# A change to a kernel

A Trainium2 kernel in raw Bass for eight cores. Each change is traced through the code before it is run; then its result is given, and at the end why.

## The inputs

From the reference program:

~~~python
kernel_name = 'mk_prb_d1_jaxref_1024_0112c8'
def setup_inputs(seed: int = 0):
    np.random.seed(seed)
    _w = jnp.asarray
    def _L0_attn_setup():
        import jax, jax.numpy as jnp
        import numpy as np
        B, T = (4, 2048)
        D_MODEL = 1024
        N_HEADS = 8
        HEAD_DIM = 256
        KV_LRANK = 64
        def _orthogonalize_per_head(w):
            chunks = w.reshape(N_HEADS, HEAD_DIM, D_MODEL)
            def ns(m):
                A = m @ m.T
                Bm = 1.5 * jnp.eye(HEAD_DIM, dtype=m.dtype) - 0.5 * A
                return Bm @ m
            return jax.vmap(ns)(chunks).reshape(w.shape)
        key = jax.random.key(seed)
        ks = jax.random.split(key, 6)
        def lin(k, out_dim, in_dim):
            bound = 1.0 / np.sqrt(in_dim)
            return jax.random.uniform(k, (out_dim, in_dim), jnp.float32, -bound, bound)
        Wq = _orthogonalize_per_head(lin(ks[0], N_HEADS * HEAD_DIM, D_MODEL))
        return {'x': jax.random.normal(ks[1], (B, T, D_MODEL), jnp.float32), 'Wq': Wq, 'Wkv_down': lin(ks[2], KV_LRANK, D_MODEL), 'Wk_up': lin(ks[3], N_HEADS * HEAD_DIM, KV_LRANK), 'Wv_up': lin(ks[4], N_HEADS * HEAD_DIM, KV_LRANK), 'Wo': lin(ks[5], D_MODEL, N_HEADS * HEAD_DIM)}
    _L0_attn_in = _L0_attn_setup()
    def _L0_ffn_setup():
        import jax, jax.numpy as jnp
        import numpy as np
        BLOCK = 16
        _GRID = jnp.array([0.0, 0.5, 1.0, 1.5, 2.0, 3.0, 4.0, 6.0], dtype=jnp.float32)
        _MID = jnp.array([0.25, 0.75, 1.25, 1.75, 2.5, 3.5, 5.0], dtype=jnp.float32)
        def fp4_quant_dequant(x):
            shape = x.shape
            xb = x.reshape(shape[:-1] + (shape[-1] // BLOCK, BLOCK))
            scale = jnp.max(jnp.abs(xb), axis=-1, keepdims=True) / 6.0
            scale = jnp.maximum(scale, jnp.float32(1e-12))
            xn = xb / scale
            idx = jnp.searchsorted(_MID, jnp.abs(xn))
            q = _GRID[idx] * jnp.sign(xn) * scale
            return q.reshape(shape)
        def fp4_linear(x, w):
            xq = fp4_quant_dequant(x)
            wq = fp4_quant_dequant(w)
            return jnp.einsum('bsk,nk->bsn', xq, wq)
        key = jax.random.key(seed)
        k1, k2, k3, k4 = jax.random.split(key, 4)
        H, I = (1024, 2816)
        x = jax.random.normal(k1, (4, 4096, H), dtype=jnp.float32)
        w_gate = jax.random.normal(k2, (I, H), dtype=jnp.float32) * 0.02
        w_up = jax.random.normal(k3, (I, H), dtype=jnp.float32) * 0.02
        w_down = jax.random.normal(k4, (H, I), dtype=jnp.float32) * 0.02
        return {'x': x, 'w_gate': w_gate, 'w_up': w_up, 'w_down': w_down}
    _L0_ffn_in = _L0_ffn_setup()
    _d = {
        "L0_attn_x": _L0_attn_in["x"],
        "L0_attn_Wq": _L0_attn_in["Wq"],
        "L0_attn_Wkv_down": _L0_attn_in["Wkv_down"],
        "L0_attn_Wk_up": _L0_attn_in["Wk_up"],
        "L0_attn_Wv_up": _L0_attn_in["Wv_up"],
        "L0_attn_Wo": _L0_attn_in["Wo"],
        "L0_ffn_w_gate": _L0_ffn_in["w_gate"],
        "L0_ffn_w_up": _L0_ffn_in["w_up"],
        "L0_ffn_w_down": _L0_ffn_in["w_down"],
    }
    _x0 = _d["L0_attn_x"]
    _d["L0_attn_x"] = jax.random.normal(jax.random.fold_in(jax.random.key(seed), 1), (4, 4096, 1024), dtype=_x0.dtype)
    del _x0
    return _d
~~~

## The kernel

This version passes the check below. Parts that the changes do not touch are left out, as marked.

~~~python
import numpy as np
import contextlib
import concourse.bass as bass
import concourse.mybir as mybir
from concourse.bass_utils import run_bass_kernel_spmd
F32 = mybir.dt.float32
BF16 = mybir.dt.bfloat16
AF = mybir.ActivationFunctionType
ALU = mybir.AluOpType
AX = mybir.AxisListType
D = 1024
TC = 2048
TB = 4096
NH, HD = 8, 256
DQ = NH * HD
LR = 64
IF = 2816
KC = D // 128
SCALE = 1.0 / 16.0
BOUND2 = (SCALE * 1.02) ** 2
GRID = 2.0 ** 19
SIX = 6.0 * GRID
KADD = 12.5 * 2.0 ** 38
SHRINK = 1.0 - 2.0 ** -22
HCH = [(0, 512), (512, 512), (1024, 512), (1536, 512), (2048, 512), (2560, 256)]
HGR = [(0, 1024), (1024, 1024), (2048, 768)]
ORD = [0, 1, 2, 3, 4, 5, 6, 7, 8, 9, 10, 11, 12, 13, 14, 15]
VO_AT = {4: 0, 5: 1, 6: 2, 7: 3}
LOADS = [("x", 0), ("x", 1), ("x", 2), ("x", 3), ("w", 0), ("w", 1), ("x", 4), ("x", 5), ("w", 2), ("w", 3),
         ("x", 6), ("x", 7), ("w", 4), ("w", 5), ("w", 6), ("w", 7)] + [("x", p) for p in range(8, 16)]
LOAD_OF = {v: m for m, v in enumerate(LOADS)}
JOBS = """T0 T1 K0 T2 T3 W0 K1 Q00 T4 Q01 T5 K2 W1 Q02 Q10 T6 Q11 Q12 T7 W2 K3 Q20 Q03 Q13 W3 Q21 T8 Q22 Q23 T9
          Q30 T10 K4 Q31 T11 Q32 T12 K5 Q33 T13 T14 K6 K7 T15 K8""".split()
KCH = [(512 * c, 512) for c in range(7)] + [(3584, 256), (3840, 256)]
KBANK = [6, 7, 6, 7, 6, 7, 6, 7, 7]
KLAST = [0, 1, 2, 3, 4, 5, 6, 8]
QGROUPS = [["Q00"], ["Q01"], ["Q02", "Q10"], ["Q11"], ["Q12", "Q20"], ["Q03", "Q13", "Q21"], ["Q22"],
           ["Q23", "Q30"], ["Q31"], ["Q32"], ["Q33"]]
QGROUP_OF = {q: g for g, qs in enumerate(QGROUPS) for q in qs}
UNITS = [("g", i, 0, D) for i in range(22)] + [("u", i, 0, D) for i in range(22)]
K_GU = len(UNITS)
UNITS += [("x", t, 0, D) for t in ORD[:2]]
K_D = len(UNITS)
UNITS += [("d", i, c0, cl) for i in range(8) for c0, cl in HGR]
KF = len(UNITS)
for _i in range(16):
    if _i >= 1 and _i + 1 < 16:
        UNITS.append(("x", ORD[_i + 1], 0, D))
    UNITS += [("h", _i, c0, cl) for c0, cl in HGR]
NU = len(UNITS)
UNIT_OF = {u[:3]: k for k, u in enumerate(UNITS)}
EARLY = UNIT_OF[("h", 1, 0)]
EVENTS = [(it, c) for it in range(16) for c in range(32)]
NE = len(EVENTS)
def mains_before(job):
    return sum({"K": 1, "Q": 1, "W": 2}.get(b[0], 0) for b in JOBS[:JOBS.index(job)])
def norms_before(job):
    return sum(1 for b in JOBS[:JOBS.index(job)] if b[0] in "KQ")
def norms_of(job):
    return norms_before(job) + 1
def att_units(it):
    return range(KF * it // 16, KF * (it + 1) // 16)
def loads_before(k):
    return sum(1 for m in range(k % 3, k, 3) if UNITS[m][0] != "h")
def tokens_upto(k):
    return sum(1 for m in range(k + 1) if UNITS[m][0] == "x")
def at_once(k):
    return k == NU - 1 or (UNITS[k][:1] == ("h",) and UNITS[k][2] == HGR[2][0] and UNITS[k + 1][0] == "h")
class Count:
    def __init__(self):
        self.n = 0
    def up(self):
        self.n += 1
        return self.n
def build_program():
    nc = bass.Bass("TRN2", target_bir_lowering=False, dynamic_dma_scratch_size=8192)
    x_tok = nc.dram_tensor("x_tok", [16, 128, 2, D], F32, kind="ExternalInput").ap()
    Wq = nc.dram_tensor("Wq", [8, 128, 2, D], F32, kind="ExternalInput").ap()
    WkvT2 = nc.dram_tensor("WkvT2", [128, KC * 2 * LR], F32, kind="ExternalInput").ap()
    Wku = nc.dram_tensor("Wku", [128, 16 * LR], F32, kind="ExternalInput").ap()
    Wvu = nc.dram_tensor("Wvu", [128, 16 * LR], F32, kind="ExternalInput").ap()
    WoT = nc.dram_tensor("WoT", [4, 128, 4, D], F32, kind="ExternalInput").ap()
    Wg = nc.dram_tensor("Wg", [IF, D], F32, kind="ExternalInput").ap()
    Wu = nc.dram_tensor("Wu", [IF, D], F32, kind="ExternalInput").ap()
    Wd = nc.dram_tensor("Wd", [D, IF], F32, kind="ExternalInput").ap()
    constD = nc.dram_tensor("constD", [128, 168], F32, kind="ExternalInput").ap()
    o_out = nc.dram_tensor("o_out", [TC, D], F32, kind="ExternalOutput").ap()
    xq_scr = nc.dram_tensor("xq_scr", [TC, D], BF16, kind="Internal").ap()
    sums_scr = nc.dram_tensor("sums_scr", [16, 1024], F32, kind="Internal").ap()
    rcp_scr = nc.dram_tensor("rcp_scr", [16, 1024], F32, kind="Internal").ap()
    es = contextlib.ExitStack()
    def sem(name):
        return es.enter_context(nc.semaphore(name))
    def sems(name, n):
        return [sem(f"{name}{i}") for i in range(n)]
    def at(name, shape, dt, off):
        return nc.alloc_sbuf_tensor_at(name, shape, dt, offset=off)
    R0 = 8448
    WgT = at("WgT", [128, KC, IF], BF16, R0)
    WuT = at("WuT", [128, KC, IF], BF16, R0 + 45056)
    xnT = at("xnT", [128, KC, TB], BF16, R0)
    R1 = R0 + 90112
    xr = [at(f"xr{i}", [128, 2, D], F32, R0 + 65536 + 8192 * i if i < 3 else R1 + 8192 * (i - 3)) for i in range(7)]
    WdT = at("WdT", [128, 22, D], BF16, R1)
    WoB = at("WoB", [128, 16, D], BF16, R1)
    Wku_b = at("Wku_b", [128, 16 * LR], BF16, R1 + 32768)
    Wvu_b = at("Wvu_b", [128, 16, LR], BF16, R1 + 32768)
    Wab = at("Wab", [128, 4, KC, 128], BF16, R1 + 34816)
    Wkv_b = at("Wkv_b", [128, KC * 128], BF16, R1 + 43008)
    R2 = R1 + 45056
    latT2 = at("latT2", [128, TB], BF16, R2)
    latN = at("latN", [128, 32 * 128], BF16, R2 + 8192)
    hqT = [at(f"hqT{i}", [128, 22, 128], BF16, R2 + 5632 * i) for i in range(2)]
    gs = [at(f"gs{i}", [128, 512], F32, R2 + 11264 + 2048 * i) for i in range(2)]
    R3 = R2 + 16640
    qT = at("qT", [128, 4, TC], BF16, R3)
    Wvo = at("Wvo", [128, 4, D], BF16, R3 + 16384)
    R4 = R3 + 26624
    Wq_b = [at("Wq_b0", [128, 4, D], BF16, R3 + 16384), at("Wq_b1", [128, 4, D], BF16, R3 + 59392 + 1472)]
    win = [at(f"win{i}", [128, D], F32, R4 + 4096 * i) for i in range(3)]
    Mb = [at("Mb0", [128, D], BF16, R4 + 12288), at("Mb1", [128, D], BF16, R3 + 24576)]
    wqo = [at(f"wqo{i}", [128, D], BF16, R4 + 14336 + 2048 * i) for i in range(2)]
    P = [at(f"P{i}", [128, D], BF16, R4 + 18432 + 2048 * i) for i in range(4)]
    xnb = [at(f"xnb{i}", [128, D], BF16, R4 + 18432 + 2048 * i) for i in range(4)]
    xo = [at(f"xo{i}", [128, D], F32, R4 + 18432 + 4096 * i) for i in range(2)]
    sraw = at("sraw", [128, 512], F32, R4 + 26624)
    hqo = wqo + [at("hqo2", [128, D], BF16, R4 + 28672)]
    st = [at(f"st{i}", [128, 2, 2, 6], F32, R4 + 26624 + 96 * i) for i in range(2)]
    mv = at("mv", [128, 32, 2], F32, R4 + 26816)
    sd = at("sd", [128, 32], F32, R4 + 27072)
    km = at("km", [128, 8], F32, R4 + 27200)
# ... lines 132 to 148 left out
    rstd = at("rstd", [128, 32], F32, R5 + 64)
    nmr = at("nmr", [128, 32], F32, R5 + 192)
    bm2 = at("bm2", [128, 64, 2], F32, R5 + 320)
    bmgs = [at(f"bmg{i}", [128, 64], F32, (R5 + 832, R5 + 1088, R5 + 1536)[i]) for i in range(3)]
    rcp = at("rcp", [128, 64], F32, R2 + 16384)
    rs = at("rs", [128, 2, 8], F32, R5 + 1344)
    rrs = at("rrs", [128, 2, 8], F32, R5 + 1408)
    ps = es.enter_context(nc.psum_tensor("ps", [128, 8, 512], F32))
    psT = ps.bitcast(BF16)
    d_const, d_wkv, d_wku, d_wvu = [sem(n) for n in ("d_const", "d_wkv", "d_wku", "d_wvu")]
    d_x = sems("d_x", 7)
    d_xl, d_sl = sem("d_xl"), sem("d_sl")
    d_latn = sems("d_latn", 8)
    s_cast, s_wcast, s_qmax, s_kmax = [sem(n) for n in ("cast", "wcast", "qmax", "kmax")]
    d_woj = sems("d_woj", 4)
    d_win = sems("d_win", 3)
    d_qo = sems("d_qo", 2)
    d_ho = sems("d_ho", 3)
    d_sum, d_rs, d_rcp, d_rbc = [sem(n) for n in ("d_sum", "d_rs", "d_rcp", "d_rbc")]
    d_xqT = sems("d_xqT", 2)
    d_xo = sems("d_xo", 2)
    d_st = sems("d_st", 2)
    s_prep, s_con, s_mv, s_sd, s_nm, s_rs, s_apply, s_tr, s_trev = [
        sem(n) for n in ("prep", "con", "mv", "sd", "nm", "rs", "apply", "tr", "trev")]
    s_main, s_mainev, s_wab, s_wabev, s_sq, s_nrm = [
        sem(n) for n in ("main", "mainev", "wab", "wabev", "sq", "nrm")]
    s_b2, s_bs, s_diag, s_bb, s_negb = [sem(n) for n in ("b2", "bs", "diag", "bb", "negb")]
    s_sco, s_exp, s_av, s_sev, s_rec, s_ctx, s_vo, s_voev = [
        sem(n) for n in ("sco", "exp", "av", "sev", "rec", "ctx", "vo", "voev")]
    s_dv, s_w, s_mp, s_ma, s_q, s_f, s_xn = [sem(n) for n in ("dv", "w", "mp", "ma", "q", "f", "xn")]
    s_bm, s_cl = sem("bm"), sem("cl")
    s_gu, s_sil, s_h, s_dn, s_out = [sem(n) for n in ("gu", "sil", "h", "dn", "out")]
    def tokens(t):
        return x_tok[t // 2, :, t % 2, :]
    def pair_landed(p):
        m = LOAD_OF[("x", p)]
        return d_x[m % 7], 16 * (m // 7 + 1)
    def unit_rows(k):
        kind, i, c0, cl = UNITS[k]
        if kind == "x":
            return tokens(i)
        return {"g": Wg, "u": Wu, "d": Wd}[kind][i * 128:(i + 1) * 128, c0:c0 + cl]
    def out_of(k):
        if k < KF:
            return wqo[k % 2], d_qo[k % 2], 16 * (k // 2)
        return hqo[(k - KF) % 3], d_ho[(k - KF) % 3], 16 * ((k - KF) // 3)
    def bmg(k):
        return bmgs[k % 3]
    N_MAIN = 9 + 16 + 8
    with nc.Block() as blk:
        @blk.sync
        def _(e):
            def load_part(m):
                kind, i = LOADS[m]
                if m >= 7:
                    before, b = LOADS[m - 7]
                    if before == "w":
                        e.wait_ge(s_cast, b + 1)
                    else:
                        e.wait_ge(s_apply, 2 * b + 2)
                if kind == "w":
                    e.dma_start(out=xr[m % 7][:, :, :], in_=Wq[i]).then_inc(d_x[m % 7], 16)
                elif i < 15:
                    e.dma_start(out=xr[m % 7][:, :, :], in_=x_tok[i]).then_inc(d_x[m % 7], 16)
                else:
                    e.dma_start(out=xr[m % 7][:, 0, :], in_=tokens(30)).then_inc(d_x[m % 7], 16)
                    e.dma_start(out=xr[m % 7][:, 1, :], in_=tokens(31)).then_inc(d_xl, 16)
            def load(k):
                if k > 2:
                    e.wait_ge(s_q, k - 2)
                e.dma_start(out=win[k % 3][:, 0:UNITS[k][3]], in_=unit_rows(k)).then_inc(d_win[k % 3], 16)
            def put(k):
                kind, i, c0, cl = UNITS[k]
                e.wait_ge(s_f, k + 1)
                buf, done, _ = out_of(k)
                if kind == "x":
                    e.dma_start(out=xq_scr[i * 128:(i + 1) * 128, :], in_=buf[:, :]).then_inc(done, 16)
                    return
                if kind == "g":
                    dst = WgT[:, :, i * 128:(i + 1) * 128]
                elif kind == "u":
                    dst = WuT[:, :, i * 128:(i + 1) * 128]
                elif kind == "d":
                    dst = WdT[:, c0 // 128:(c0 + cl) // 128, i * 128:(i + 1) * 128]
                else:
                    dst = hqT[i % 2][:, c0 // 128:(c0 + cl) // 128, :]
                e.dma_start(out=dst, in_=buf[:, 0:cl], transpose=True).then_inc(done, 16)
            def lat_transpose(c):
                e.wait_ge(s_mainev, mains_before(f"K{KLAST[c]}") + 1)
                e.dma_start(out=latN[:, c * 512:(c + 1) * 512].rearrange("p (k m) -> p k m", m=128)[:, :, 64:128],
                            in_=latT2[0:64, c * 512:(c + 1) * 512], transpose=True).then_inc(d_latn[c], 16)
            def load_xqT(i):
                t = ORD[i]
                _, done, before = out_of(UNIT_OF[("x", t, 0)])
                e.wait_ge(done, before + 16)
                e.dma_start(out=xqT[i % 2][:, :, :], in_=xq_scr[t * 128:(t + 1) * 128, :], transpose=True).then_inc(d_xqT[i % 2], 16)
            e.dma_start(out=const[:], in_=constD).then_inc(d_const, 16)
            for m in range(len(LOADS)):
                load_part(m)
                if m == 1:
                    e.dma_start(out=win[1][:, :], in_=WkvT2).then_inc(d_wkv, 16)
                    e.dma_start(out=win[2][:, :], in_=Wku).then_inc(d_wku, 16)
                if m == 20:
                    lat_transpose(0)
                if m == 21:
                    lat_transpose(1)
            e.wait_ge(s_wcast, 2)
            for k in range(3):
                load(k)
            for c in range(2, 8):
                lat_transpose(c)
            for k in range(KF):
                if k == 0:
                    e.wait_ge(s_main, N_MAIN)
                if k == K_D:
                    e.wait_ge(s_vo, 4)
                if k == K_D + 2:
                    load_xqT(0)
                if k + 3 < KF:
                    load(k + 3)
                put(k)
            e.wait_ge(d_sum, 32 * 16)
            load_xqT(1)
            e.wait_ge(s_av, 512)
            for k in range(KF, NU):
                kind, i, c0, _ = UNITS[k]
                if kind == "h" and c0 == 0 and i >= 2:
                    e.wait_ge(s_dn, i - 1)
                if kind == "h" and c0 == 0 and k + 3 < NU and UNITS[k + 3][0] == "x":
                    load(k + 3)
                put(k)
                if kind == "x":
                    e.wait_ge(s_gu, 6 * (ORD.index(i) - 1))
                    load_xqT(ORD.index(i))
            e.wait_ge(s_out, 17)
            e.dma_start(out=o_out[ORD[15] * 128:(ORD[15] + 1) * 128, 512:1024], in_=xo[1][:, 512:1024]).then_inc(d_sl, 16)
            e.wait_ge(d_sl, 16)
        @blk.gpsimd
        def _(e):
            e.memset(powr[:, 0:2], -0.5).then_inc(s_prep, 1)
            e.memset(powr[:, 2:4], 0.5).then_inc(s_prep, 1)
            e.memset(ones[:], 1.0).then_inc(s_prep, 1)
            e.memset(selk[:], 0.5).then_inc(s_prep, 1)
            e.memset(bm2[:, :, 1], 6e-12).then_inc(s_prep, 1)
            e.memset(latN[:].rearrange("p (k m) -> p k m", m=128)[:, :, 0:64], 1.0).then_inc(s_prep, 1)
            def rescale(k):
                F = UNITS[k][3]
                NB = F // 16
# ... lines 297 to 304 left out
            def normal(k, src):
                c = UNITS[k][1]
                e.tensor_scalar(out=win[k % 3][:, :], in0=src, scalar1=nmr[:, c:c + 1], scalar2=rstd[:, c:c + 1],
                                op0=ALU.add, op1=ALU.mult).then_inc(s_xn, 1)
            e.wait_ge(s_prep, 6)
            def inverse_deviation(n, c0, cl):
                c = slice(c0, c0 + cl)
                e.wait_ge(s_mv, c0 + cl)
                e.tensor_scalar(out=sd[:, c], in0=mv[:, c, 1], scalar1=1e-5, scalar2=1.0, op0=ALU.add,
                                op1=ALU.mult).then_inc(s_sd, 1)
                e.wait_ge(s_sd, n + 1)
                e.tensor_tensor(out=rstd[:, c], in0=sd[:, c], in1=powr[:, 0:cl], op=ALU.pow).then_inc(s_rs, 1)
                e.wait_ge(s_rs, n + 1)
            def apply(t):
                if t >= 4:
                    e.wait_ge(s_tr, t - 3)
                e.tensor_scalar(out=xnb[t % 4][:, :], in0=xr[LOAD_OF[("x", t // 2)] % 7][:, t % 2, :],
                                scalar1=mv[:, t, 0:1], scalar2=rstd[:, t:t + 1], op0=ALU.subtract,
                                op1=ALU.mult).then_inc(s_apply, 1)
# ... lines 324 to 335 left out
            def load_wo(n):
                j, h = n // 2, 2 * (n % 2)
                e.dma_start(out=WoB[:, 4 * j + h:4 * j + h + 2, :], in_=WoT[j, :, h:h + 2, :]).then_inc(d_woj[j], 16)
            def sums_out(it):
                e.wait_ge(s_sev, it + 1)
                for a in range(2):
                    e.dma_start(out=sums_scr[it:it + 1, a * 512:(a + 1) * 512],
                                in_=sraw[64 * a:64 * a + 1, :]).then_inc(d_sum, 16)
            def sums_spread(it):
                e.wait_ge(d_sum, 32 * (it + 1))
                e.dma_start(out=rs[:, it % 2, :],
                            in_=sums_scr[it:it + 1, :].rearrange("o (p f) -> (o p) f", p=128)).then_inc(d_rs, 16)
            def inverse_out(it):
                e.wait_ge(s_rec, it + 1)
                e.dma_start(out=rcp_scr[it:it + 1, :].rearrange("o (p f) -> (o p) f", p=128),
                            in_=rrs[:, it % 2, :]).then_inc(d_rcp, 16)
            def inverse_spread(it):
                e.wait_ge(d_rcp, 16 * (it + 1))
                if it >= 1:
                    e.wait_ge(s_ctx, it)
                e.dma_start(out=rbc[0:64, :], in_=rcp_scr[it:it + 1, 0:512].broadcast_to([64, 512])).then_inc(d_rbc, 16)
                e.dma_start(out=rbc[64:128, :], in_=rcp_scr[it:it + 1, 512:1024].broadcast_to([64, 512])).then_inc(d_rbc, 16)
            def square(k):
                cl = UNITS[k][3]
                e.wait_ge(s_w, k + 1)
                if k >= 2:
                    e.wait_ge(s_f, k - 1)
                e.tensor_tensor(out=Mb[k % 2][:, 0:cl], in0=win[k % 3][:, 0:cl], in1=win[k % 3][:, 0:cl],
                                op=ALU.mult).then_inc(s_mp, 1)
            def clamp(k):
                NB = UNITS[k][3] // 16
                if k >= 3:
                    e.wait_ge(s_f, k - 2)
                e.wait_ge(s_bm, k)
                e.tensor_scalar(out=bmg(k)[:, 0:NB], in0=bm2[:, 0:NB, 0], scalar1=6e-12, scalar2=1.0, op0=ALU.max,
                                op1=ALU.mult).then_inc(s_cl, 1)
            PIECES = {(0, 0): 0, (0, 1): 1, (0, 2): 2, (0, 3): 3, (1, 2): 4, (1, 3): 5, (2, 2): 6, (2, 3): 7}
            e.wait_ge(s_main, N_MAIN)
            e.dma_start(out=Wvu_b[:].rearrange("p c l -> p (c l)"), in_=Wvu).then_inc(d_wvu, 16)
            for it in range(16):
                for step, k in enumerate(att_units(it)):
                    if k > 0:
                        clamp(k)
                    if (it, step) in PIECES:
                        load_wo(PIECES[(it, step)])
                    if it >= 1 and step == 0:
                        sums_out(it - 1)
                    if it >= 1 and step == 1:
                        sums_spread(it - 1)
                        inverse_out(it - 1)
                    if it >= 1 and step == 2:
                        inverse_spread(it - 1)
                    if UNITS[k + 1][0] == "x":
                        e.wait_ge(d_win[(k + 1) % 3], 16 * (loads_before(k + 1) + 1))
                        normal(k + 1, win[(k + 1) % 3][:, :])
                    square(k)
            sums_out(15)
            sums_spread(15)
            inverse_out(15)
            inverse_spread(15)
            e.wait_ge(s_av, 512)
            def load_xo(i):
                if i >= 2:
                    e.wait_ge(d_st[i % 2], 16 * (i // 2))
                e.dma_start(out=xo[i % 2][:, :], in_=tokens(ORD[i])).then_inc(d_xo[i % 2], 16)
            def store(i):
                t = ORD[i]
                e.wait_ge(s_out, i + 1)
                e.dma_start(out=o_out[t * 128:(t + 1) * 128, :], in_=xo[i % 2][:, :]).then_inc(d_st[i % 2], 16)
            load_xo(0)
            load_xo(1)
            for k in (KF - 2, KF - 1):
                e.wait_ge(out_of(k)[1], out_of(k)[2] + 16)
            for k in range(KF, NU):
                kind, i, c0, _ = UNITS[k]
                if k == KF + 2:
                    e.wait_ge(s_ctx, 16)
                if not at_once(k):
                    e.wait_ge(s_w, k + 2)
                rescale(k)
                if kind == "h" and c0 == 0 and i >= 2:
                    store(i - 2)
                if kind == "h" and c0 == HGR[1][0] and i >= 2:
                    load_xo(i)
                if kind == "h" and c0 == 0 and k + 3 < NU and UNITS[k + 3][0] == "x":
                    e.wait_ge(d_win[k % 3], 16 * (loads_before(k + 3) + 1))
                    normal(k + 3, win[k % 3][:, :])
            store(14)
            e.wait_ge(s_out, 16)
            e.dma_start(out=o_out[ORD[15] * 128:(ORD[15] + 1) * 128, 0:512], in_=xo[1][:, 0:512]).then_inc(d_st[1], 16)
            e.wait_ge(d_st[0], 128)
            e.wait_ge(d_st[1], 128)
        @blk.tensor
        def _(e):
            def transposes(p):
                for t in (2 * p, 2 * p + 1):
                    e.wait_ge(s_apply, t + 1)
                    if t >= 2:
                        e.wait_ge(s_trev, t - 1)
                    for c in range(KC):
                        mm = e.transpose(psT[:, 2 + t % 2, c * 128:(c + 1) * 128],
                                         xnb[t % 4][:, c * 128:(c + 1) * 128], ident[:, :])
                    mm.then_inc(s_tr, 1)
            def norm(job):
                r = norms_before(job)
                e.wait_ge(s_sq, r + 1)
                if job[0] == "K":
# ... lines 443 to 447 left out
                    e.matmul(ps[:, KBANK[ci], s0:s0 + cl], selk[:, :], sq[r % 2][:, 0:cl],
                             start=True, stop=True).then_inc(s_nrm, 1)
                else:
                    j, g = int(job[1]), QGROUP_OF[job]
                    if g >= 2:
# ... lines 453 to 455 left out
            def main(job, w, c0, cl):
                n = mains_before(job)
                if n >= 2:
                    e.wait_ge(s_mainev, n - 1)
                for kc in range(KC):
                    mm = e.matmul(ps[:, n % 2, 0:cl], w(kc), xnT[:, kc, c0:c0 + cl],
                                  start=(kc == 0), stop=(kc == KC - 1))
                mm.then_inc(s_main, 1)
            def wab(job):
                n, j = mains_before(job), int(job[1])
# ... lines 466 to 468 left out
                for half in range(2):
                    if n + half >= 2:
                        e.wait_ge(s_mainev, n + half - 1)
                    for kc in range(4 * half, 4 * half + 4):
                        for a in range(2):
                            m0 = (kc % 4) * 128 + a * 64
                            for c in range(2):
                                hc = 4 * j + 2 * a + c
                                mm = e.matmul(ps[:, (n + half) % 2, m0:m0 + 64],
                                              Wq_b[j % 2][:, 2 * a + c, kc * 128:(kc + 1) * 128], Wku_b[:, hc * 64:hc * 64 + 64],
                                              start=(c == 0), stop=(c == 1))
                    mm.then_inc(s_main, 1)
            e.wait_ge(s_prep, 6)
            e.wait_ge(s_con, 4)
            def keep_running(n):
                for _ in range(n):
                    e.matmul(ps[:, 7, 0:128], selk[:, :], ident[:, :], start=True, stop=True)
            IDLE = {"T0": 64, "T1": 16, "K0": 16}
            last = None
            for job in JOBS:
# ... lines 489 to 505 left out
                if last is not None:
                    norm(last)
                last = job if job[0] in "KQ" else None
            norm(last)
            def scores(ev):
                it, c = EVENTS[ev]
                qc, j = it // 4, it % 4
                for a in range(2):
                    r = slice(64 * a, 64 * a + 64)
                    mm = e.matmul(ps[:, 2 * (ev % 2) + a, :], latT2[r, c * 128:(c + 1) * 128],
                                  qT[r, j, qc * 512:(qc + 1) * 512], start=True, stop=True)
                mm.then_inc(s_sco, 1)
            def wvo(it, n, m):
                j, b = VO_AT[it], 4 + 2 * ((it + 1) % 2)
                if n == 0 and m == 0:
                    e.wait_ge(d_wvu, 16)
                    e.wait_ge(d_woj[j], 32)
                    e.wait_ge(s_ctx, it)
                for h in range(2):
                    hc = (2 * j + h) * 2 + m
                    mm = e.matmul(ps[h * 64:(h + 1) * 64, b + n, :], Wvu_b[:, hc, :],
                                  WoB[:, hc, n * 512:(n + 1) * 512], start=(m == 0), stop=(m == 1))
                if n == 1 and m == 1:
                    mm.then_inc(s_vo, 1)
            def context(ev):
                it, c = EVENTS[ev]
                if c == 0 and it >= 2:
                    e.wait_ge(s_ctx, it - 1)
                if c == 0 and it - 1 in VO_AT:
                    e.wait_ge(s_voev, VO_AT[it - 1] + 1)
                if it == 0 and c % 4 == 0:
                    e.wait_ge(d_latn[c // 4], 16)
                b = 4 + 2 * (it % 2)
                for n, w0 in enumerate((c * 128 + 64, c * 128)):
                    for a in range(2):
                        mm = e.matmul(ps[64 * a:64 * a + 64, b + n, :], latN[:, w0:w0 + 64],
                                      P[(32 * it + c) % 4][:, a * 512:(a + 1) * 512], start=(c == 0), stop=(c == 31))
                mm.then_inc(s_av, 1)
            e.wait_ge(s_mainev, N_MAIN)
            scores(0)
            scores(1)
            e.wait_ge(s_diag, 1)
            e.matmul(ps[:, 6, 0:8], ones[:, :], diag[:, :], start=True, stop=True).then_inc(s_bb, 1)
            for ev in range(2, NE + 2):
                e.wait_ge(s_exp, ev - 1)
                if ev < NE:
                    scores(ev)
                context(ev - 2)
                it, c = EVENTS[ev - 2]
                if it in VO_AT and 27 <= c < 31:
                    wvo(it, (c - 27) // 2, (c - 27) % 2)
            def gate_up(t):
                e.wait_ge(d_xqT[t % 2], 16 * (t // 2 + 1))
                for ci, (c0, cl) in enumerate(HCH):
                    cg = 6 * t + ci
                    if cg == 2:
                        e.wait_ge(s_ctx, 15)
                    if cg >= 3:
                        e.wait_ge(s_h, cg - 2)
                    b = 2 * (cg % 3)
                    for kc in range(KC):
                        e.matmul(ps[:, b, 0:cl], xqT[t % 2][:, kc, :], WgT[:, kc, c0:c0 + cl],
                                 start=(kc == 0), stop=(kc == KC - 1))
                    for kc in range(KC):
                        mm = e.matmul(ps[:, b + 1, 0:cl], xqT[t % 2][:, kc, :], WuT[:, kc, c0:c0 + cl],
                                      start=(kc == 0), stop=(kc == KC - 1))
                    mm.then_inc(s_gu, 1)
            def down(i):
                t = ORD[i]
                if i == 0:
                    e.wait_ge(s_ctx, 16)
                if i >= 1:
                    e.wait_ge(s_out, i)
                for j in range(4):
                    for n in range(2):
                        e.matmul(ps[:, 6 + n, :], qT[:, j, t * 128:(t + 1) * 128],
                                 Wvo[:, j, n * 512:(n + 1) * 512], start=(j == 0), stop=False)
                for c in range(22):
                    if c in (0, 8, 16):
                        _, done, before = out_of(UNIT_OF[("h", i, c * 128)])
                        e.wait_ge(done, before + 16)
                    for n in range(2):
                        mm = e.matmul(ps[:, 6 + n, :], hqT[i % 2][:, c, :],
                                      WdT[:, c, n * 512:(n + 1) * 512], start=False, stop=(c == 21))
                mm.then_inc(s_dn, 1)
            def last_down():
                t = ORD[15]
                e.wait_ge(s_h, 94)
                for j in range(4):
                    for n in range(2):
                        e.matmul(ps[:, n, :], qT[:, j, t * 128:(t + 1) * 128],
                                 Wvo[:, j, n * 512:(n + 1) * 512], start=(j == 0), stop=False)
                for c in range(16):
                    if c in (0, 8):
                        _, done, before = out_of(UNIT_OF[("h", 15, c * 128)])
                        e.wait_ge(done, before + 16)
                    for n in range(2):
                        e.matmul(ps[:, n, :], hqT[1][:, c, :], WdT[:, c, n * 512:(n + 1) * 512],
                                 start=False, stop=False)
                _, done, before = out_of(UNIT_OF[("h", 15, 2048)])
                e.wait_ge(done, before + 16)
                for n in range(2):
                    for c in range(16, 22):
                        mm = e.matmul(ps[:, n, :], hqT[1][:, c, :], WdT[:, c, n * 512:(n + 1) * 512],
                                      start=False, stop=(c == 21))
                    mm.then_inc(s_dn, 1)
            for k in (K_GU - 2, K_GU - 1):
                e.wait_ge(out_of(k)[1], out_of(k)[2] + 16)
# ... lines 614 to 622 left out
        def _(e):
            e.preload_act_table(AF.Exp)
            def evict_t(p):
                for t in (2 * p, 2 * p + 1):
                    e.wait_ge(s_tr, t + 1)
                    e.activation(out=xnT[:, :, t * 128:(t + 1) * 128],
                                 in_=psT[:, 2 + t % 2, :].rearrange("p (c n) -> p c n", c=KC),
                                 func=AF.Identity).then_inc(s_trev, 1)
            def evict_main(job, dst, cl):
                n, r = mains_before(job), norms_before(job)
                src = ps[:, n % 2, 0:cl]
                e.wait_ge(s_main, n + 1)
                if r >= 2:
                    e.wait_ge(s_nrm, r - 1)
                e.activation(out=sq[r % 2][:, 0:cl], in_=src, func=AF.Square).then_inc(s_sq, 1)
                e.activation(out=dst, in_=src, func=AF.Identity).then_inc(s_mainev, 1)
            def evict_wab(job):
                n, j = mains_before(job), int(job[1])
                for half in range(2):
                    e.wait_ge(s_main, n + half + 1)
                    e.activation(out=Wab[:, j, 4 * half:4 * half + 4, :].rearrange("p k m -> p (k m)"),
                                 in_=ps[:, (n + half) % 2, :], func=AF.Identity).then_inc(s_mainev, 1)
            def square(k):
                cl = UNITS[k][3]
                e.wait_ge(s_w, k + 1)
                if k >= 2:
                    e.wait_ge(s_f, k - 1)
                e.activation(out=Mb[k % 2][:, 0:cl], in_=win[k % 3][:, 0:cl], func=AF.Square).then_inc(s_ma, 1)
            for job in JOBS:
# ... lines 652 to 663 left out
                if job[0] == "Q":
                    j, qc = int(job[1]), int(job[2])
                    evict_main(job, qT[:, j, qc * 512:(qc + 1) * 512], 512)
            e.wait_ge(s_negb, 1)
            for ev in range(NE):
# ... lines 669 to 678 left out
            def silu(i, g):
                for ci in (2 * g, 2 * g + 1):
                    cg, cl = 6 * i + ci, HCH[ci][1]
                    e.wait_ge(s_gu, cg + 1)
                    if cg >= 2:
                        e.wait_ge(s_h, cg - 1)
                    e.activation(out=gs[cg % 2][:, 0:cl], in_=ps[:, 2 * (cg % 3), 0:cl], func=AF.Silu).then_inc(s_sil, 1)
# ... lines 686 to 699 left out
        def _(v):
            dv = Count()
            def blocks(k):
                F = UNITS[k][3]
                return win[k % 3][:, 0:F].rearrange("p (b w) -> p b w", w=16)
            def block_max(k):
                NB = UNITS[k][3] // 16
# ... lines 707 to 715 left out
            def unit_max(k):
                v.tensor_reduce(out=bm2[:, 0:UNITS[k][3] // 16, 0], in_=blocks(k), axis=AX.X, op=ALU.max,
                                apply_absolute_value=True).then_inc(s_bm, 1)
            def inverse(k):
                NB = UNITS[k][3] // 16
                v.wait_ge(s_cl, k)
                v.reciprocal(rcp[:, 0:NB], bmg(k)[:, 0:NB]).then_inc(s_dv, 1)
                return dv.up()
            def to_unit(k, ready):
                NB = UNITS[k][3] // 16
                v.wait_ge(s_dv, ready)
                v.scalar_tensor_tensor(out=blocks(k), in0=blocks(k), scalar=-SHRINK * SIX,
                                       in1=rcp[:, 0:NB].unsqueeze(2).broadcast_to([128, NB, 16]),
                                       op0=ALU.mult, op1=ALU.mult).then_inc(s_w, 1)
            def to_grid_up(k):
                F = UNITS[k][3]
                if k < KF:
                    v.wait_ge(s_mp, k + 1)
                else:
                    v.wait_ge(s_ma, k - KF + 1)
                v.scalar_tensor_tensor(out=win[k % 3][:, 0:F], in0=Mb[k % 2][:, 0:F], scalar=KADD,
                                       in1=win[k % 3][:, 0:F], op0=ALU.add, op1=ALU.add).then_inc(s_dv, 1)
                return dv.up()
            def to_grid_down(k, up):
                F = UNITS[k][3]
                v.wait_ge(s_dv, up)
                v.scalar_tensor_tensor(out=Mb[k % 2][:, 0:F], in0=Mb[k % 2][:, 0:F], scalar=KADD,
                                       in1=win[k % 3][:, 0:F], op0=ALU.add, op1=ALU.subtract).then_inc(s_q, 1)
            def to_grid(k):
                to_grid_down(k, to_grid_up(k))
            def from_grid(k):
                F = UNITS[k][3]
                NB = F // 16
                dst, done, before = out_of(k)
                v.wait_ge(s_q, k + 1)
                if before:
                    v.wait_ge(done, before)
                v.scalar_tensor_tensor(out=dst[:, 0:F].rearrange("p (b w) -> p b w", w=16),
                                       in0=Mb[k % 2][:, 0:F].rearrange("p (b w) -> p b w", w=16),
                                       scalar=1.0 if UNITS[k][0] == "x" else 1.0 / (SIX * SIX),
                                       in1=bmg(k)[:, 0:NB].unsqueeze(2).broadcast_to([128, NB, 16]),
                                       op0=ALU.mult, op1=ALU.mult).then_inc(s_f, 1)
            def key_norms(c):
                v.wait_ge(s_nrm, norms_of(f"K{KLAST[c]}"))
                v.tensor_reduce(out=km[:, c:c + 1], in_=ps[:, 6 + c % 2, :], axis=AX.X, op=ALU.max).then_inc(s_kmax, 1)
            def query_norms(g):
                v.wait_ge(s_nrm, norms_of(QGROUPS[g][-1]))
                v.tensor_reduce(out=qm[:, g:g + 1], in_=ps[:, 4 + g % 2, :], axis=AX.X, op=ALU.max).then_inc(s_qmax, 1)
            def statistics(n, p, tiles):
                for a in tiles:
                    for hf in range(2):
                        v.bn_stats(out=st[n % 2][:, a, hf, :],
                                   in_=xr[LOAD_OF[("x", p)] % 7][:, a, hf * 512:(hf + 1) * 512]).then_inc(s_dv, 1)
                        dv.up()
                v.wait_ge(s_dv, dv.n)
                for a in tiles:
                    v.bn_aggr(out=mv[:, 2 * p + a, :], in_=st[n % 2][:, a, :, :]).then_inc(s_mv, 1)
            def pair(p):
                v.wait_ge(*pair_landed(p))
                v.wait_ge(s_dv, dv.n)
                if p >= 2:
                    v.wait_ge(s_mv, 2 * p - 2)
                statistics(p, p, (0, 1))
            def cast(j):
                for h in (2 * j, 2 * j + 1):
                    m = LOAD_OF[("w", h)]
                    v.wait_ge(d_x[m % 7], 16 * (m // 7 + 1))
                    if j >= 2:
                        v.wait_ge(s_main, mains_before(f"W{j - 2}") + 2)
                    v.tensor_copy(out=Wq_b[j % 2][:, 2 * (h % 2):2 * (h % 2) + 2, :], in_=xr[m % 7][:, :, :]).then_inc(s_cast, 1)
# ... lines 786 to 838 left out
            v.wait_ge(s_kmax, 8)
            v.wait_ge(s_qmax, len(QGROUPS))
            v.tensor_reduce(out=kmx[:, :], in_=km[:, :], axis=AX.X, op=ALU.max).then_inc(s_dv, 1)
            dv.up()
            v.tensor_reduce(out=qmx[:, :], in_=qm[:, :], axis=AX.X, op=ALU.max).then_inc(s_dv, 1)
            v.wait_ge(s_dv, dv.up())
            v.tensor_scalar(out=b2[:, :], in0=qmx[:, :], scalar1=kmx[:, 0:1], scalar2=BOUND2,
                            op0=ALU.mult, op1=ALU.mult).then_inc(s_b2, 1)
            v.wait_ge(s_bs, 1)
            v.tensor_scalar(out=diag[:, :], in0=const[:, 0:8], scalar1=bs[:, 0:1], scalar2=-1.0,
                            op0=ALU.mult, op1=ALU.mult).then_inc(s_diag, 1)
            v.wait_ge(s_bb, 1)
            v.tensor_reduce(out=negB[:, :], in_=ps[:, 6, 0:8].rearrange("p (j a) -> p j a", a=2), axis=AX.X,
                            op=ALU.min).then_inc(s_negb, 1)
            def sums_evict(it):
                v.wait_ge(s_av, 32 * (it + 1))
                if it >= 1:
                    v.wait_ge(d_sum, 32 * it)
                v.tensor_copy(out=sraw[:, :], in_=ps[:, 5 + 2 * (it % 2), :]).then_inc(s_sev, 1)
            def recip(it):
                v.wait_ge(d_rs, 16 * (it + 1))
                v.reciprocal(rrs[:, it % 2, :], rs[:, it % 2, :]).then_inc(s_rec, 1)
            def context_evict(it):
                qc, j = it // 4, it % 4
                v.wait_ge(d_rbc, 32 * (it + 1))
                v.tensor_tensor(out=qT[:, j, qc * 512:(qc + 1) * 512], in0=ps[:, 4 + 2 * (it % 2), :], in1=rbc[:, :],
                                op=ALU.mult).then_inc(s_ctx, 1)
            def wvo_evict(j):
                v.wait_ge(s_vo, j + 1)
                v.tensor_copy(out=Wvo[:, j, :].rearrange("p (c n) -> p c n", c=2),
                              in_=ps[:, 6 - 2 * (j % 2):8 - 2 * (j % 2), :]).then_inc(s_voev, 1)
            for it in range(16):
                for step, k in enumerate(att_units(it)):
                    if k == 0:
                        continue
                    if UNITS[k][0] == "x":
                        v.wait_ge(s_xn, tokens_upto(k))
                    v.wait_ge(d_win[k % 3], 16 * (loads_before(k) + 1))
                    unit_max(k)
                    if k >= 2:
                        from_grid(k - 2)
                    up = to_grid_up(k - 1)
                    inverted = inverse(k)
                    to_grid_down(k - 1, up)
                    if step == 0 and it - 1 in VO_AT:
                        wvo_evict(VO_AT[it - 1])
                    if it >= 1 and step == 0:
                        sums_evict(it - 1)
                    if it >= 1 and step == 1:
                        recip(it - 1)
                    if it >= 1 and step == 3:
                        context_evict(it - 1)
                    to_unit(k, inverted)
            up = to_grid_up(KF - 1)
            from_grid(KF - 2)
            to_grid_down(KF - 1, up)
            from_grid(KF - 1)
            sums_evict(15)
            def add(i):
                v.wait_ge(s_dn, i + 1)
                v.wait_ge(d_xo[i % 2], 16 * (i // 2 + 1))
                v.tensor_tensor(out=xo[i % 2][:, :].rearrange("p (c n) -> p c n", c=2),
                                in0=xo[i % 2][:, :].rearrange("p (c n) -> p c n", c=2), in1=ps[:, 6:8, :],
                                op=ALU.add).then_inc(s_out, 1)
            def products(k):
                _, i, g0, _ = UNITS[k]
                for ci in (g0 // 512, g0 // 512 + 1):
                    cg = 6 * i + ci
                    c0, cl = HCH[ci]
                    v.wait_ge(s_sil, cg + 1)
                    v.tensor_tensor(out=win[k % 3][:, c0 - g0:c0 - g0 + cl], in0=gs[cg % 2][:, 0:cl],
                                    in1=ps[:, 2 * (cg % 3) + 1, 0:cl], op=ALU.mult).then_inc(s_h, 1)
            for k in range(KF, NU):
                kind, i, g0, _ = UNITS[k]
                if kind == "x":
                    if k + 1 == EARLY:
                        products(EARLY)
                    v.wait_ge(s_xn, tokens_upto(k))
                else:
                    if k != EARLY:
                        products(k)
                    v.wait_ge(s_h, 6 * i + g0 // 512 + 2)
                inverted = block_max(k)
                if k > KF and not at_once(k - 1):
                    to_grid(k - 1)
                to_unit(k, inverted)
                if k == KF:
                    recip(15)
                if k == KF + 1:
                    context_evict(15)
                if kind == "h" and g0 == 0 and i >= 2:
                    add(i - 2)
                if at_once(k):
                    to_grid(k)
            add(14)
            v.wait_ge(d_xo[1], 16 * 8)
            for n in range(2):
                v.wait_ge(s_dn, 16 + n)
                v.tensor_tensor(out=xo[1][:, n * 512:(n + 1) * 512], in0=xo[1][:, n * 512:(n + 1) * 512],
                                in1=ps[:, n, :], op=ALU.add).then_inc(s_out, 1)
    es.close()
    return nc
# ... lines 941 to 956 left out
    def rows(w, n):
        return np.ascontiguousarray(w.reshape(-1, n, 128, w.shape[1]).transpose(0, 2, 1, 3))
# ... lines 959 to 972 left out
def kernel(**inputs):
    in_maps = make_inputs(inputs)
    nc = build_program()
    res = run_bass_kernel_spmd(nc, in_maps, core_ids=list(range(8)))
    out = np.empty((4, TB, D), np.float32)
    for c in range(8):
        b, hf = c // 2, c % 2
        out[b, hf * TC:(hf + 1) * TC] = np.asarray(res.results[c]["o_out"], np.float32)
    return out
~~~

## The check

Each version is built for the chip and then run in the instruction-level simulator with its race detector on. The run must end, and the outputs must be finite and agree with the reference within bounds. A version can fail by a data race, a semaphore race, a deadlock, NaN or inf, wrong values, a read of memory that it has not written, or a refusal by the build. The simulator fills memory that was never written with NaN and refuses most reads of bytes that still belong to an earlier tile. The race detector takes semaphore waits and drains, with what follows from them, as order. Queue order serves between TensorE's matmuls and transposes, except in the row-tile case below; on another engine it does not order a compute instruction's write after an earlier compute instruction's read, whatever the distance. It also counts as data races, when nothing orders them, two engines on one PSUM bank and 32-partition quadrant, reads included; two matmuls from different row tiles of one tiling mode into one bank and quadrant; and two Pool instructions in which different Q7 cores both read or both write the same 16 partitions, the cores being counted from each operand's start partition. A wait on an engine's compute instruction covers its earlier compute instructions. Most reads of SBUF or PSUM bytes last written under another tensor's name are refused, padding included.

## Change 1, to the kernel above

~~~diff
--- before.py
+++ after.py
@@ -25,7 +25,8 @@
 HCH = [(0, 512), (512, 512), (1024, 512), (1536, 512), (2048, 512), (2560, 256)]
 HGR = [(0, 1024), (1024, 1024), (2048, 768)]
 ORD = [0, 1, 2, 3, 4, 5, 6, 7, 8, 9, 10, 11, 12, 13, 14, 15]
-VO_AT = {4: 0, 5: 1, 6: 2, 7: 3}
+VO_AT = {2: 0, 3: 1, 4: 2, 5: 3}
+OP_AT = {6 + t: t for t in range(8)}
 LOADS = [("x", 0), ("x", 1), ("x", 2), ("x", 3), ("w", 0), ("w", 1), ("x", 4), ("x", 5), ("w", 2), ("w", 3),
          ("x", 6), ("x", 7), ("w", 4), ("w", 5), ("w", 6), ("w", 7)] + [("x", p) for p in range(8, 16)]
 LOAD_OF = {v: m for m, v in enumerate(LOADS)}
@@ -41,7 +42,9 @@
 K_GU = len(UNITS)
 UNITS += [("x", t, 0, D) for t in ORD[:2]]
 K_D = len(UNITS)
-UNITS += [("d", i, c0, cl) for i in range(8) for c0, cl in HGR]
+UNITS += [("d", i, c0, cl) for c0, cl in HGR[:2] for i in range(8)]
+K_D2 = len(UNITS)
+UNITS += [("d", i, *HGR[2]) for i in range(8)]
 KF = len(UNITS)
 for _i in range(16):
     if _i >= 1 and _i + 1 < 16:
@@ -86,6 +89,7 @@
     constD = nc.dram_tensor("constD", [128, 168], F32, kind="ExternalInput").ap()
     o_out = nc.dram_tensor("o_out", [TC, D], F32, kind="ExternalOutput").ap()
     xq_scr = nc.dram_tensor("xq_scr", [TC, D], BF16, kind="Internal").ap()
+    oa_scr = nc.dram_tensor("oa_scr", [8, 128, D], F32, kind="Internal").ap()
     sums_scr = nc.dram_tensor("sums_scr", [16, 1024], F32, kind="Internal").ap()
     rcp_scr = nc.dram_tensor("rcp_scr", [16, 1024], F32, kind="Internal").ap()
     es = contextlib.ExitStack()
@@ -106,6 +110,7 @@
     Wku_b = at("Wku_b", [128, 16 * LR], BF16, R1 + 32768)
     Wvu_b = at("Wvu_b", [128, 16, LR], BF16, R1 + 32768)
     Wab = at("Wab", [128, 4, KC, 128], BF16, R1 + 34816)
+    oa = [at(f"oa{i}", [128, D], F32, R1 + 34816 + 4096 * i) for i in range(2)]
     Wkv_b = at("Wkv_b", [128, KC * 128], BF16, R1 + 43008)
     R2 = R1 + 45056
     latT2 = at("latT2", [128, TB], BF16, R2)
@@ -168,6 +173,8 @@
     d_xqT = sems("d_xqT", 2)
     d_xo = sems("d_xo", 2)
     d_st = sems("d_st", 2)
+    d_oax, d_oas = sems("d_oax", 2), sems("d_oas", 2)
+    s_op, s_oa = sem("op"), sem("oa")
     s_prep, s_con, s_mv, s_sd, s_nm, s_rs, s_apply, s_tr, s_trev = [
         sem(n) for n in ("prep", "con", "mv", "sd", "nm", "rs", "apply", "tr", "trev")]
     s_main, s_mainev, s_wab, s_wabev, s_sq, s_nrm = [
@@ -242,6 +249,7 @@
                 _, done, before = out_of(UNIT_OF[("x", t, 0)])
                 e.wait_ge(done, before + 16)
                 e.dma_start(out=xqT[i % 2][:, :, :], in_=xq_scr[t * 128:(t + 1) * 128, :], transpose=True).then_inc(d_xqT[i % 2], 16)
+            AT_SECOND = {att_units(it)[1]: it for it in range(16)}
             e.dma_start(out=const[:], in_=constD).then_inc(d_const, 16)
             for m in range(len(LOADS)):
                 load_part(m)
@@ -266,7 +274,21 @@
                     load_xqT(0)
                 if k + 3 < KF:
                     load(k + 3)
+                if k == K_D2:
+                    for a in range(2):
+                        e.wait_ge(d_oas[a], 64)
                 put(k)
+                if k in AT_SECOND:
+                    it = AT_SECOND[k]
+                    if it - 1 in OP_AT:
+                        t = OP_AT[it - 1]
+                        e.wait_ge(s_oa, t + 1)
+                        e.dma_start(out=oa_scr[t], in_=oa[t % 2][:, :]).then_inc(d_oas[t % 2], 16)
+                    if it in OP_AT:
+                        t = OP_AT[it]
+                        if t >= 2:
+                            e.wait_ge(d_oas[t % 2], 16 * (t // 2))
+                        e.dma_start(out=oa[t % 2][:, :], in_=tokens(t)).then_inc(d_oax[t % 2], 16)
             e.wait_ge(d_sum, 32 * 16)
             load_xqT(1)
             e.wait_ge(s_av, 512)
@@ -397,11 +419,13 @@
             def load_xo(i):
                 if i >= 2:
                     e.wait_ge(d_st[i % 2], 16 * (i // 2))
-                e.dma_start(out=xo[i % 2][:, :], in_=tokens(ORD[i])).then_inc(d_xo[i % 2], 16)
+                e.dma_start(out=xo[i % 2][:, :], in_=oa_scr[i] if i < 8 else tokens(ORD[i])).then_inc(d_xo[i % 2], 16)
             def store(i):
                 t = ORD[i]
                 e.wait_ge(s_out, i + 1)
                 e.dma_start(out=o_out[t * 128:(t + 1) * 128, :], in_=xo[i % 2][:, :]).then_inc(d_st[i % 2], 16)
+            for a in range(2):
+                e.wait_ge(d_oas[a], 64)
             load_xo(0)
             load_xo(1)
             for k in (KF - 2, KF - 1):
@@ -527,12 +551,22 @@
                                   WoB[:, hc, n * 512:(n + 1) * 512], start=(m == 0), stop=(m == 1))
                 if n == 1 and m == 1:
                     mm.then_inc(s_vo, 1)
+            def attn_out(it, n, j):
+                t, b = OP_AT[it], 4 + 2 * ((it + 1) % 2)
+                if n == 0 and j == 0:
+                    e.wait_ge(s_ctx, it)
+                mm = e.matmul(ps[:, b + n, :], qT[:, j, t * 128:(t + 1) * 128], Wvo[:, j, n * 512:(n + 1) * 512],
+                              start=(j == 0), stop=(j == 3))
+                if n == 1 and j == 3:
+                    mm.then_inc(s_op, 1)
             def context(ev):
                 it, c = EVENTS[ev]
                 if c == 0 and it >= 2:
                     e.wait_ge(s_ctx, it - 1)
                 if c == 0 and it - 1 in VO_AT:
                     e.wait_ge(s_voev, VO_AT[it - 1] + 1)
+                if c == 0 and it - 1 in OP_AT:
+                    e.wait_ge(s_oa, OP_AT[it - 1] + 1)
                 if it == 0 and c % 4 == 0:
                     e.wait_ge(d_latn[c // 4], 16)
                 b = 4 + 2 * (it % 2)
@@ -554,6 +588,8 @@
                 it, c = EVENTS[ev - 2]
                 if it in VO_AT and 27 <= c < 31:
                     wvo(it, (c - 27) // 2, (c - 27) % 2)
+                if it in OP_AT and 21 <= c < 29:
+                    attn_out(it, (c - 21) // 4, (c - 21) % 4)
             def gate_up(t):
                 e.wait_ge(d_xqT[t % 2], 16 * (t // 2 + 1))
                 for ci, (c0, cl) in enumerate(HCH):
@@ -576,7 +612,7 @@
                     e.wait_ge(s_ctx, 16)
                 if i >= 1:
                     e.wait_ge(s_out, i)
-                for j in range(4):
+                for j in range(4 if i >= 8 else 0):
                     for n in range(2):
                         e.matmul(ps[:, 6 + n, :], qT[:, j, t * 128:(t + 1) * 128],
                                  Wvo[:, j, n * 512:(n + 1) * 512], start=(j == 0), stop=False)
@@ -586,7 +622,7 @@
                         e.wait_ge(done, before + 16)
                     for n in range(2):
                         mm = e.matmul(ps[:, 6 + n, :], hqT[i % 2][:, c, :],
-                                      WdT[:, c, n * 512:(n + 1) * 512], start=False, stop=(c == 21))
+                                      WdT[:, c, n * 512:(n + 1) * 512], start=(i < 8 and c == 0), stop=(c == 21))
                 mm.then_inc(s_dn, 1)
             def last_down():
                 t = ORD[15]
@@ -863,6 +899,12 @@
                 v.wait_ge(d_rbc, 32 * (it + 1))
                 v.tensor_tensor(out=qT[:, j, qc * 512:(qc + 1) * 512], in0=ps[:, 4 + 2 * (it % 2), :], in1=rbc[:, :],
                                 op=ALU.mult).then_inc(s_ctx, 1)
+            def attn_add(t):
+                v.wait_ge(d_oax[t % 2], 16 * (t // 2 + 1))
+                v.wait_ge(s_op, t + 1)
+                v.tensor_tensor(out=oa[t % 2][:, :].rearrange("p (c n) -> p c n", c=2),
+                                in0=oa[t % 2][:, :].rearrange("p (c n) -> p c n", c=2),
+                                in1=ps[:, 6 - 2 * (t % 2):8 - 2 * (t % 2), :], op=ALU.add).then_inc(s_oa, 1)
             def wvo_evict(j):
                 v.wait_ge(s_vo, j + 1)
                 v.tensor_copy(out=Wvo[:, j, :].rearrange("p (c n) -> p c n", c=2),
@@ -877,17 +919,19 @@
                     unit_max(k)
                     if k >= 2:
                         from_grid(k - 2)
+                    if it >= 1 and step == 3:
+                        context_evict(it - 1)
                     up = to_grid_up(k - 1)
                     inverted = inverse(k)
                     to_grid_down(k - 1, up)
                     if step == 0 and it - 1 in VO_AT:
                         wvo_evict(VO_AT[it - 1])
+                    if step == 0 and it - 1 in OP_AT:
+                        attn_add(OP_AT[it - 1])
                     if it >= 1 and step == 0:
                         sums_evict(it - 1)
                     if it >= 1 and step == 1:
                         recip(it - 1)
-                    if it >= 1 and step == 3:
-                        context_evict(it - 1)
                     to_unit(k, inverted)
             up = to_grid_up(KF - 1)
             from_grid(KF - 2)
~~~

### Trace

1. Hunks in order.
 - Constants: `VO_AT` moves from iterations 4..7 to 2..5, and `OP_AT` = {6:0 .. 13:7} is new.
 - `UNITS`: the "d" units are regrouped by column group, with a new index `K_D2`.
 - DRAM: `oa_scr` [8,128,D] F32. SBUF: `oa[0..1]` at R1+34816 and R1+38912, 4096 bytes each.
 - Semaphores: `d_oax`, `d_oas` (two each), `s_op`, `s_oa`.
 - Sync: `AT_SECOND`, a wait of 64 on both `d_oas` at `k == K_D2`, and stores and loads of `oa` after `put(k)`.
 - Pool: `load_xo` reads `oa_scr` for i < 8, after waiting for 64 on both `d_oas`.
 - Tensor: `attn_out` in banks 4..7, a `s_oa` wait in `context`, and `down` without its qT product for i < 8, with `start` moved to c == 0.
 - Vector: `attn_add` is new, and `context_evict` is earlier within step 3.

2. Unit numbers. "g" and "u" give 44, so K_GU = 44. Two "x" units give K_D = 46. HGR[:2] times 8 gives 16, so K_D2 = 62. The last 8 give KF = 70, the same as before. `att_units(it)` = range(70*it//16, 70*(it+1)//16): it 0 is 0..3, it 2 is 8..12, it 6 is 26..29, it 7 is 30..34, it 13 is 56..60, it 14 is 61..64, it 15 is 65..69.

3. Does moving `VO_AT` outrun the Wo loads? `PIECES` places pieces 6 and 7 at (2,2) and (2,3), and iteration 2 has five steps. `wvo` for j waits `d_woj[j]` for 32, at it = 2 for j = 0 and it = 5 for j = 3. Banks: it = 2 gives b = 4+2*(3%2) = 6, and `wvo_evict(0)` reads 6:8. It = 3 gives b = 4, and `wvo_evict(1)` reads 4:6. `e.wait_ge(s_ctx, it)` guarantees that the previous iteration's banks were evicted, with `sums_evict` earlier on the same Vector queue and covered by that wait. Closed.

4. Are the bytes of `oa` free? WdT holds chunk n at R1+2048n, so `oa` (offsets 34816 to 43008) lies under chunks 17..20, which only HGR[2] units write. That is why those units moved last and why K_D2 has a wait. WoB ends at offset 32768 and Wvu_b at 34816, so neither overlaps. Wab did occupy these bytes. Sync passed `e.wait_ge(s_main, N_MAIN)` at k = 0, which covers the Tensor reads of Wab and, through them, the evictions that wrote it. The first access to `oa` is the DMA load under its own name. Closed by that wait.

5. Are `attn_out`'s operands ready? At it = 6, t = 0 it reads qT columns 0..127 for all j, context rows from iterations 0..3. At it = 13, t = 7 ends at column 1023, from iterations 4..7. `s_ctx >= it` covers both. Wvo j = 3 is written by `wvo_evict(3)` at it = 6 step 0, ahead of `context_evict(5)` at step 3, and the wait of 6 on `s_ctx` covers it. Banks: it = 6 gives b = 6, `attn_add(0)` reads 6:8. It = 7 gives b = 4, `attn_add(1)` reads 4:6. `context` at c == 0 of the following iteration waits `s_oa`. `attn_add` precedes `sums_evict` at step 0 and depends only on work of iteration it-1. Closed.

6. Can the earlier `context_evict` stall Vector? It needs `d_rbc`, from `inverse_spread(it-1)` at Pool step 2, which needs `s_rec` from `recip` at Vector step 1. Pool's step-2 `clamp` and later square use units already served by Vector. At step 3 Pool's `clamp(k)` needs `s_bm` k and `s_f` k-2, both from instructions before the moved call. No cycle arises there.

7. First trips of the `oa` traffic. `AT_SECOND` keys are the second units: 27 for it 6, 31 for it 7, 36 for it 8, 40, 44, 49, 53, 57 for it 13, 62 for it 14, 66 for it 15. At k = 27 sync does `put(27)` and then loads `oa[0]` with tokens(0). Unit 27's `s_f` comes in Vector's loop at k = 29, still iteration 6, so `attn_add(0)` at k = 30 gets its data. At k = 31 sync waits `s_oa` 1, stores t = 0 and loads t = 1. At k = 36 it stores t = 1, waits `d_oas[0]` 16 and loads t = 2. The pattern works.

8. Last trips. At k = 53 (it 12), t = 5 is stored and t = 6 is loaded. At k = 57 (it 13), t = 6 is stored and t = 7 is loaded. Store of t = 7 belongs to it = 14, hence k = 62, and sits after `put(k)`. Totals after k = 57: `d_oas[0]` has t = 0, 2, 4, 6, which is 64; `d_oas[1]` has t = 1, 3, 5, which is 48.

9. Where does sync stand at k = 62? K_D2 is also 62. The body first issues `load(65)`, then runs `if k == K_D2: for a in range(2): e.wait_ge(d_oas[a], 64)`, then `put(k)`, then the `AT_SECOND` block. The wait for a = 1 needs 64 while only 48 can have arrived. The missing 16 come from `e.dma_start(out=oa_scr[t], ...)` with t = 7, later on this same queue.

10. Can anything else raise `d_oas[1]`? The only `.then_inc(d_oas[t % 2], 16)` is that store in sync. Pool merely waits on it. The count cannot reach 64, whatever the timing. Sync stays there, units 62 and up are never put and loads from 66 on are never issued, so Vector stops at unit 66's `d_win` wait, if not sooner at the output-buffer wait.

11. The remaining places: `down` for i < 8 starts its group at c == 0 in both banks 6 and 7, so the omitted qT product leaves no stale sum, and `load_xo` would supply tokens plus attention output. These come after the stall. `xqT`'s offset is on a line left out and its use did not change.

12. Forecast: steps 8 to 10 give a certain stop on every schedule. None of the earlier accesses examined showed an unordered pair. The sync queue is expected to wait at K_D2 for a store it has yet to issue, and the run to end as a deadlock.

Verdict before the run: it deadlocks (chance of passing: 2 in 100).

### Result

The version deadlocked.

~~~text
DeadlockException: Deadlock detected!
simulate(): machine quiescent with 5 timeline(s) still parked — deadlock:
  Core 0: SP waits for an instruction of its own.
  Core 0: SP is stuck at I-473 (EventSemaphore, just before kernel.py:242): d_oas1 (Sem150) is 48 and must be >= 64. SP I-477 (DMACopy, kernel.py:286) would add 16, but comes 4 instructions after this wait, on the same engine.
  Core 0: PL is stuck at I-1433 (EventSemaphore, just before kernel.py:392): bm (Sem188) is 65 and must be >= 66. DVE I-12340 (TensorReduce, kernel.py:753) would add 1, but comes 1 instruction after I-12339, where DVE is stuck; 3 more instructions would add to it.
  Core 0: DVE is stuck at I-12339 (EventSemaphore, just before kernel.py:753): d_win0 (Sem129) is 352 and must be >= 368. SP I-479 (DMACopy, kernel.py:226) would add 16, but comes 6 instructions after I-473, where SP is stuck; 5 more instructions would add to it.
  Core 0: ACT is stuck at I-10652 (EventSemaphore, just before kernel.py:721): gu (Sem190) is 2 and must be >= 3. PE I-6498 (Matmult, kernel.py:606) would add 1, but comes 16 instructions after I-6482, where PE is stuck; 93 more instructions would add to it.
  Core 0: PE is stuck at I-6482 (EventSemaphore, just before kernel.py:603): ctx (Sem178) is 14 and must be >= 15. DVE I-12373 (TensorTensor, kernel.py:900) would add 1, but comes 34 instructions after I-12339, where DVE is stuck; 1 more instruction would add to it.
~~~

## Trying a fix

Steps 8 to 10 found this fault: SP's wait finds d_oas1 at 48 against 64, and DMACopy I-477, the t = 7 store, comes 4 instructions later. The repair must issue that store before the K_D2 wait, which still has to precede put(62) over `oa`.

~~~diff
--- before.py
+++ after.py
@@ -275,8 +275,4 @@
                 if k + 3 < KF:
                     load(k + 3)
-                if k == K_D2:
-                    for a in range(2):
-                        e.wait_ge(d_oas[a], 64)
-                put(k)
                 if k in AT_SECOND:
                     it = AT_SECOND[k]
@@ -290,4 +286,8 @@
                             e.wait_ge(d_oas[t % 2], 16 * (t // 2))
                         e.dma_start(out=oa[t % 2][:, :], in_=tokens(t)).then_inc(d_oax[t % 2], 16)
+                if k == K_D2:
+                    for a in range(2):
+                        e.wait_ge(d_oas[a], 64)
+                put(k)
             e.wait_ge(d_sum, 32 * 16)
             load_xqT(1)
~~~

At k = 62 the t = 7 store now waits only for `s_oa` 8, raised at Vector unit 61, before the `s_q` 63 that load(65) already awaited. Then both `d_oas` reach 64 before put(62) overwrites `oa`. Earlier `oa` transfers now precede put(k), and their waits also rest on finished Vector work. The remaining risk is a fault in the tail that the stall hid, such as in `down` or `load_xo`; their counts and banks look sound. Chance of passing: 88 in 100.

The patched version passed the check.

The run confirms that the version with the store of t = 7 ahead of the wait passes; it was not run on a chip. The patch cures the fault and keeps the change whole. It gives up issuing the `oa` transfers behind `put(k)`: at the nine units that carry them (27 to 62, one in each of iterations 6 to 14), the put now queues after them. One clause is too broad, "their waits also rest on finished Vector work": `e.wait_ge(d_oas[t % 2], 16 * (t // 2))` rests on an earlier store DMA.

## Why change 1 failed

A wait for a total is met only if every increment in that total can be issued without passing the wait. Here the waiting queue is the only one that raises the count, so the order of its own statements decides, and no timing can help. The rule follows from each engine running its own instruction stream in program order.

Before the change nothing used these bytes between the main jobs and the WdT transposes, so sync had no store to await there.

A chip would hang too: the code puts the wait ahead of its only producer on one sequencer, and the Trainium skill's page on debugging hangs lists unsatisfiable semaphore waits as a cause (not run).

The trace in hindsight. The trace's forecast was right, and steps 8 to 10 decided it. Step 10's "unit 66's `d_win` wait" is where DVE stopped, since `loads_before(66)` is 22 and 16 × 23 = 368. Step 4's "covers the Tensor reads of Wab" rests on job-loop lines that are left out, and step 11 says that `xqT`'s offset is too. The count of 14 on `ctx` bears out step 6 for the first 14 calls of `context_evict`. The deadlock alone leaves put(62) over `oa` (step 4) and step 11 open; the patched version, which keeps those accesses, settles them as far as the check goes.

To carry over. When a wait for a total is added to an unrolled issue loop, compute the iteration at which the last increment is issued and its position in that body: if the same queue issues it after the wait, the wait can never be met.
